# A change to a kernel

A Trainium2 kernel in raw Bass. Each change is traced through the code before it is run; then its result is given, and at the end why.

## The inputs

From the reference program:

~~~python
kernel_name = 'mk_decoder_preln_d2_seqx_r8_0bd736'
~~~

The reference program's inputs, by name, type and shape:

~~~text
x: float32 [16, 256, 128]
ctx_512: float32 [16, 64, 64]
L0_attn_in_proj_w: float32 [512, 128]
L0_attn_conv_w: float32 [256, 1, 4]
L0_attn_conv_b: float32 [256]
L0_attn_x_proj_w: float32 [40, 256]
L0_attn_dt_proj_w: float32 [256, 8]
L0_attn_dt_proj_b: float32 [256]
L0_attn_A_log: float32 [256, 16]
L0_attn_D: float32 [256]
L0_attn_out_proj_w: float32 [128, 256]
L0_attn_gate_w: float32 [8, 128]
L0_attn_w1: float32 [8, 512, 128]
L0_attn_w2: float32 [8, 128, 512]
L0_xattn_Wk: float32 [128, 128]
L0_xattn_bk: float32 [128]
L0_xattn_Wq: float32 [128, 128]
L0_xattn_bq: float32 [128]
L0_xattn_Wv: float32 [128, 128]
L0_xattn_bv: float32 [128]
L0_xattn_Wck: float32 [64, 128]
L0_xattn_bck: float32 [128]
L0_xattn_Wcq: float32 [128, 128]
L0_xattn_bcq: float32 [128]
L0_xattn_Wcv: float32 [64, 128]
L0_xattn_bcv: float32 [128]
L0_xattn_Wp: float32 [128, 128]
L0_xattn_bp: float32 [128]
L0_ffn_clip_x: float32 [1]
L0_ffn_clip_down: float32 [1]
L0_ffn_w_gate: float32 [352, 128]
L0_ffn_w_up: float32 [352, 128]
L0_ffn_w_down: float32 [128, 352]
L1_attn_w_in: float32 [128, 128]
L1_attn_w_out: float32 [128, 128]
L1_attn_w_gate: float32 [128, 128]
L1_attn_b_gate: float32 [128]
L1_attn_log_decay: float32 [64]
L1_attn_frequency: float32 [64]
L1_attn_coupling: float32 [4, 16, 16]
L1_attn_w_mlp1: float32 [512, 128]
L1_attn_b_mlp1: float32 [512]
L1_attn_w_mlp2: float32 [128, 512]
L1_attn_b_mlp2: float32 [128]
L1_attn_ln1_g: float32 [128]
L1_attn_ln1_b: float32 [128]
L1_attn_ln2_g: float32 [128]
L1_attn_ln2_b: float32 [128]
L1_xattn_ln1_g: float32 [128]
L1_xattn_ln1_b: float32 [128]
L1_xattn_ln2_g: float32 [128]
L1_xattn_ln2_b: float32 [128]
L1_xattn_a1_wq: float32 [16, 128, 32]
L1_xattn_a1_wk: float32 [16, 128, 32]
L1_xattn_a1_wv: float32 [16, 128, 32]
L1_xattn_a1_li1_w: float32 [512, 128]
L1_xattn_a1_li1_b: float32 [128]
L1_xattn_a1_lnx_g: float32 [128]
L1_xattn_a1_lnx_b: float32 [128]
L1_xattn_a1_lny_g: float32 [128]
L1_xattn_a1_lny_b: float32 [128]
L1_xattn_a1_ln3_g: float32 [128]
L1_xattn_a1_ln3_b: float32 [128]
L1_xattn_a1_li2_w: float32 [128, 512]
L1_xattn_a1_li2_b: float32 [512]
L1_xattn_a1_li3_w: float32 [512, 128]
L1_xattn_a1_li3_b: float32 [128]
L1_xattn_a2_wq: float32 [16, 128, 32]
L1_xattn_a2_wk: float32 [16, 64, 32]
L1_xattn_a2_wv: float32 [16, 64, 32]
L1_xattn_a2_li1_w: float32 [512, 128]
L1_xattn_a2_li1_b: float32 [128]
L1_xattn_a2_lnx_g: float32 [128]
L1_xattn_a2_lnx_b: float32 [128]
L1_xattn_a2_lny_g: float32 [64]
L1_xattn_a2_lny_b: float32 [64]
L1_xattn_a2_ln3_g: float32 [128]
L1_xattn_a2_ln3_b: float32 [128]
L1_xattn_a2_li2_w: float32 [128, 512]
L1_xattn_a2_li2_b: float32 [512]
L1_xattn_a2_li3_w: float32 [512, 128]
L1_xattn_a2_li3_b: float32 [128]
L1_ffn_Wr: float32 [8, 128]
L1_ffn_W1: float32 [8, 512, 128]
L1_ffn_W2: float32 [8, 128, 256]
~~~

## The kernel

This version passes the check below. Parts that the changes do not touch are left out, as marked.

~~~python
import itertools
import math
from contextlib import ExitStack
import concourse.bass as bass
from concourse import mybir
F32 = mybir.dt.float32
BF16 = mybir.dt.bfloat16
I32 = mybir.dt.int32
U32 = mybir.dt.uint32
ACT = mybir.ActivationFunctionType
ALU = mybir.AluOpType
AX_X = mybir.AxisListType.X
P = 128
NB, L = 16, 256
NT = NB * L // P
TB = L // P
C = 128
EPS = 1e-5
# ... lines 19 to 21 left out
def wait(eng, sem, value):
    if isinstance(value, int) and value <= 0:
        return
    eng.wait_ge(sem, value)
def turns(eng, n, first=1, last=0):
    for t in range(min(first, n)):
        yield t
    if n - last > first:
        with eng.Fori(first, n - last) as t:
            yield t
    for t in range(max(first, n - last), n):
        yield t
class Steps:
    def __init__(self, eng, sem):
        self.eng, self.sem = eng, sem
        self.base, self.n = 0, 0
        self.turn, self.per_turn, self.origin, self.peeled = None, None, None, 0
    def begin(self, turn):
        if isinstance(turn, int):
            if self.origin is None:
                self.base += self.n
            else:
                assert self.n == self.per_turn or self.n == 0, (self.n, self.per_turn)
                self.base = self.origin + turn * self.per_turn if not isinstance(self.turn, int) else self.base + self.n
            self.peeled = turn + 1
        else:
            if self.origin is None:
                self.per_turn = self.n
                self.base += self.n
                self.origin = self.base - self.peeled * self.per_turn
            assert self.n == self.per_turn, (self.n, self.per_turn)
            self.base = self.origin + turn * self.per_turn
        self.turn, self.n = turn, 0
    def done(self, ins):
        self.n += 1
        ins.then_inc(self.sem, 1)
    def sync(self):
        self.eng.wait_ge(self.sem, self.base + self.n)
    def do(self, ins):
        self.done(ins)
        self.sync()
    def hold(self, cell):
        self.sync()
        self.done(self.eng.tensor_tensor(cell[:, 1:2], cell[:, 0:1], cell[:, 0:1], ALU.add))
# ... lines 66 to 73 left out
    def sb(self, name, shape, dt=F32):
        return self.ctx.enter_context(self.nc.sbuf_tensor(self.prefix + name, shape, dt))
    def ps(self, name, shape, dt=F32):
# ... lines 77 to 84 left out
class Norm:
    def __init__(self, sc, tag, tiles):
        self.tiles = tiles
        self.stat = sc.sb(tag + "stat", [P, tiles, 8])
        self.rstd = sc.sb(tag + "rstd", [P, tiles, 1])
        self.power = sc.sb(tag + "power", [P, tiles, 1])
        self.var = sc.sb(tag + "var", [P, tiles, 1])
        self.cell = sc.sb(tag + "cell", [P, 2])
        self.var_ready = sc.sem(tag + "var_ready")
        self.rstd_ready = sc.sem(tag + "rstd_ready")
        self.power_ready = sc.sem(tag + "power_ready")
    def setup(self, pool):
        pool.memset(self.power[:], -0.5).then_inc(self.power_ready, 1)
        pool.memset(self.cell[:], 0.0).then_inc(self.power_ready, 1)
        pool.wait_ge(self.power_ready, 2)
    def root(self, nc, pool, turn):
        pool.wait_ge(self.var_ready, turn + 1)
        nc.gpsimd.tensor_tensor(self.rstd[:], self.var[:], self.power[:], ALU.pow).then_inc(self.rstd_ready, 1)
    def rows(self, nc, ve, st, turn, src, dst):
        self.stats(nc, ve, st, turn, src)
        self.scaled(nc, ve, st, turn, src, dst)
    def stats(self, nc, ve, st, turn, src):
        if isinstance(turn, int) and turn == 0:
            ve.wait_ge(self.power_ready, 2)
        st.hold(self.cell)
        for t in range(self.tiles):
            st.done(nc.vector.bn_stats(self.stat[:, t, 0:6], src(t)))
        st.hold(self.cell)
        for t in range(self.tiles):
            st.done(nc.vector.bn_aggr(self.stat[:, t, 6:8], self.stat[:, t, 0:6]))
        st.sync()
        nc.vector.tensor_scalar(self.var[:], self.stat[:, :, 7:8], EPS, None, ALU.add).then_inc(self.var_ready, 1)
    def scaled(self, nc, ve, st, turn, src, dst):
        ve.wait_ge(self.rstd_ready, turn + 1)
        for t in range(self.tiles):
            st.done(nc.vector.tensor_scalar(dst(t), src(t), self.stat[:, t, 6:7], self.rstd[:, t, 0:1],
                                            ALU.subtract, ALU.mult))
# ... lines 122 to 127 left out
    eng.affine_select(out=ident, in_=ident, compare_op=ALU.not_equal, fill=1.0, base=0,
                      pattern=[[-1, ident.shape[-1]]], channel_multiplier=1).then_inc(sem, 1)
# ... lines 130 to 153 left out
    def __init__(self, sc, ring=NT):
# ... lines 155 to 163 left out
        for k, row in enumerate((self.first[:, i, :], self.second[:, i % self.ring, :])):
            nc.gpsimd.indirect_dma_start(xs, bass.IndirectOffsetOnAxis(self.idx[:, k, i:i + 1], 0), row, None).then_inc(self.sent, 16)
def mamba(nc, xres, rt, ident, dram, mtag, store):
    NS, GN = 16, 4
    NG = NS // GN
    TAPS = 4
# ... lines 170 to 177 left out
    with ExitStack() as ctx:
        sc = Scope(nc, ctx, "s1_")
# ... lines 180 to 192 left out
        norm = Norm(sc, "n_", TB)
        stat = sc.sb("stat", [P, NT, 8])
        var = sc.sb("var", [P, NT, 1])
        nmean = sc.sb("nmean", [P, NT])
        dd = sc.sb("dd", [P, 2, P])
        cell = sc.sb("cell", [P, 2])
        h = sc.sb("h", [P, TB, C])
        xn = [sc.sb(f"xn{s}", [P, TB, C]) for s in range(2)]
        shift = sc.sb("shift", [P, TB])
# ... lines 202 to 207 left out
        bc = sc.sb("bc", [32, L])
# ... lines 209 to 229 left out
        before = sc.sb("before", [P, P])
# ... lines 231 to 233 left out
        both = sc.sb("both", [P, T, E])
# ... lines 235 to 243 left out
        rest, seek = (spent[:, T * E * k:T * E * (k + 1)].rearrange("p (t e) -> p t e", e=E) for k in range(2))
# ... lines 245 to 259 left out
        turnP, outP = resP[:, 0, :], endsP[:, 1, :].rearrange("p (g c) -> p g c", g=TB)
# ... lines 261 to 267 left out
        S = {n: sc.sem(n) for n in names}
        block = ctx.enter_context(nc.Block())
        def rows(buf, t):
            return buf[:, TB * t:TB * t + TB, :] if isinstance(t, int) else buf[:, bass.ds(t * TB, TB), :]
        def cols(buf, t):
            return buf[:, TB * t:TB * t + TB] if isinstance(t, int) else buf[:, bass.ds(t * TB, TB)]
        def row(buf, t, g):
            i = t * TB + g
            return buf[:, i, :] if isinstance(i, int) else buf[:, bass.ds(i, 1), :]
# ... lines 277 to 287 left out
        def _(sp):
            pairs = [(conv[:, k, :], dram["s1_conv"][k:k + 1, :].to_broadcast([P, 256])) for k in range(TAPS)]
# ... lines 290 to 296 left out
        def _(pool):
# ... lines 298 to 305 left out
            def front(t):
# ... lines 307 to 310 left out
                rstd = norm.rstd[:, :, 0]
                nc.gpsimd.tensor_tensor(shift[:], cols(nmean, t), rstd, ALU.mult).then_inc(S["shifts"], 1)
# ... lines 313 to 396 left out
        def _(ac):
            def norm_in(t):
                ac.wait_ge(S["shifts"], t + 1)
                wait(ac, S["grown"], t)
                for g in range(TB):
                    ins = nc.scalar.activation(h[:, g, :], row2(xres, t, g), ACT.Identity, bias=shift[:, g:g + 1],
                                               scale=norm.rstd[:, g, :])
# ... lines 404 to 432 left out
            def shares(lump):
                mine = first12[:, lump * T:lump * T + T, :]
# ... lines 435 to 441 left out
            def turn_in(t):
                ac.wait_ge(S["turned"], t + 1)
                wait(ac, S["projected"], 2 * t)
                nc.scalar.activation(xnT[:, TAPS - 1:], turnP, ACT.Copy).then_inc(S["xnT_ready"], 1)
# ... lines 446 to 688 left out
        def _(ve):
# ... lines 690 to 700 left out
                nc.vector.tensor_scalar(var[:, lo:hi], stat[:, lo:hi, 7:8], EPS, None, ALU.add).then_inc(S["means"], 1)
                nc.vector.tensor_scalar(nmean[:, lo:hi], stat[:, lo:hi, 6], -1.0, None, ALU.mult).then_inc(S["means"], 1)
# ... lines 703 to 713 left out
            nc.vector.tensor_scalar(aneg[:], aneg[:], -1.0, None, ALU.mult).then_inc(S["setup"], 1)
# ... lines 715 to 746 left out
            def choose(lump):
# ... lines 748 to 751 left out
                mine = lgs[:, lump * T:lump * T + T, :]
# ... lines 753 to 818 left out
def mlp(nc, xres, ident, dram, tag, src, dst):
    G = 4
    N = NT // G
    W = G * P
    H = 4
    with ExitStack() as ctx:
        sc = Scope(nc, ctx, tag)
# ... lines 826 to 830 left out
        norm = Norm(sc, "n_", G)
        xn = [sc.sb(f"xn{s}", [P, G, C]) for s in range(2)]
# ... lines 833 to 835 left out
        turnP = sc.ps("turnP", [P, W])
        outP = [sc.ps(f"outP{s}", [P, G, C]) for s in range(2)]
        hidP = [sc.ps(f"hidP{s}", [P, W]) for s in range(4)]
        names = ("front_loaded", "loaded", "step", "tail_step", "xn_ready", "turned", "xT_ready", "hidden", "acted", "out", "out_used")
        S = {n: sc.sem(n) for n in names}
        block = ctx.enter_context(nc.Block())
        def row(buf, t, g):
            i = t * G + g
            return buf[:, i, :] if isinstance(i, int) else buf[:, bass.ds(i, 1), :]
        def rows(buf, t):
            return buf[:, G * t:G * t + G, :] if isinstance(t, int) else buf[:, bass.ds(t * G, G), :]
# ... lines 847 to 865 left out
        def _(ac):
            def turn_in(t, s):
                ac.wait_ge(S["turned"], t + 1)
                wait(ac, S["hidden"], (t - 1) * H)
                nc.scalar.activation(xT[s][:], turnP[:], ACT.Identity, scale=ln[:, 0:1], bias=ln[:, 1:2]
                                     ).then_inc(S["xT_ready"], 1)
# ... lines 872 to 874 left out
            for t, s in groups(ac):
# ... lines 876 to 878 left out
                for c in range(H):
                    ac.wait_ge(S["hidden"], t * H + c + 1)
                    nc.scalar.activation(act[s][:, c, :], hidP[c][:], ACT.Gelu, bias=b1[:, c:c + 1]).then_inc(S["acted"], 1)
        @block.tensor
        def _(pe):
            pe.wait_ge(S["front_loaded"], 32)
            def turn(t, s):
                pe.wait_ge(S["xn_ready"], t + 1)
                wait(pe, S["xT_ready"], t)
                for g in range(G):
                    ins = nc.tensor.transpose(turnP[:, g * P:(g + 1) * P], xn[s][:, g, :], ident[:])
                ins.then_inc(S["turned"], 1)
            def hid(t, s):
# ... lines 892 to 895 left out
            def out(t, s):
                wait(pe, S["out_used"], t - 1)
# ... lines 898 to 913 left out
        def _(ve):
            st = Steps(ve, S["step"])
            def front(t, s):
                wait(ve, S["turned"], t - 1)
                norm.rows(nc, ve, st, t, lambda g: row(src, t, g), lambda g: xn[s][:, g, :])
                st.sync()
                nc.vector.tensor_copy(seen[:], xn[s][:, 0, 0:1]).then_inc(S["xn_ready"], 1)
            def carry(t):
                mine = rows(dst, t)
                st.do(nc.vector.tensor_tensor(mine, mine, rows(src, t), ALU.add))
                st.done(nc.vector.tensor_tensor(mine, mine, b2[:].unsqueeze(1).to_broadcast([P, G, C]), ALU.add))
            def take(t, s):
                ve.wait_ge(S["out"], t + 1)
                st.sync()
                nc.vector.tensor_tensor(rows(dst, t), rows(dst, t), outP[s][:], ALU.add).then_inc(S["out_used"], 1)
# ... lines 929 to 942 left out
def mlp_route(nc, xres, ident, dram, tag, mtag, src, rt, store):
    G = 4
    N = NT // G
    W = G * P
# ... lines 947 to 953 left out
    with ExitStack() as ctx:
        sc = Scope(nc, ctx, tag)
# ... lines 956 to 961 left out
        norm = Norm(sc, "n_", G)
        rnorm = Norm(sc, "r_", G)
        xn = [sc.sb(f"xn{s}", [P, G, C]) for s in range(2)]
# ... lines 965 to 970 left out
        before = sc.sb("before", [P, P])
# ... lines 972 to 974 left out
        rest = sc.sb("rest", [P, G, E])
        seek = sc.sb("seek", [P, G, E])
        hot = sc.sb("hot", [P, 2, G, E])
        both = sc.sb("both", [P, G, E])
# ... lines 979 to 992 left out
        turnP = sc.ps("turnP", [P, W])
        outP = [sc.ps(f"outP{s}", [P, G, C]) for s in range(2)]
# ... lines 995 to 998 left out
        S = {n: sc.sem(n) for n in names}
        block = ctx.enter_context(nc.Block())
        def rows(buf, t):
            return buf[:, G * t:G * t + G, :]
# ... lines 1003 to 1010 left out
        def _(pool):
# ... lines 1012 to 1017 left out
            for k, row in enumerate((first, second)):
                pool.iota(row[:, :, C], pattern=[[1, NT]], base=CAP * k, channel_multiplier=NT, **exact).then_inc(S["consts"], 1)
# ... lines 1020 to 1042 left out
        def _(ac):
            def turn_in(t):
                ac.wait_ge(S["turned"], t + 1)
                wait(ac, S["hidden"], (t - 1) * H)
                nc.scalar.activation(xT[t % 2][:], turnP[:], ACT.Identity, scale=ln[:, 0:1], bias=ln[:, 1:2]
                                     ).then_inc(S["xT_ready"], 1)
# ... lines 1049 to 1051 left out
            for t in range(N + 4):
                if t < N:
                    wait(ac, S["out"], t - 1)
                    for c in range(H):
                        ac.wait_ge(S["hidden"], t * H + c + 1)
                        nc.scalar.activation(act[t % 2][:, c, :], hidP[c][:], ACT.Gelu, bias=b1[:, c:c + 1]).then_inc(S["acted"], 1)
# ... lines 1058 to 1073 left out
        def _(pe):
            pe.wait_ge(S["front_loaded"], 32)
            def turn(t):
                pe.wait_ge(S["xn_ready"], t + 1)
                wait(pe, S["xT_ready"], t)
                for g in range(G):
                    ins = nc.tensor.transpose(turnP[:, g * P:(g + 1) * P], xn[t % 2][:, g, :], ident[:])
                ins.then_inc(S["turned"], 1)
            def hid(t):
# ... lines 1083 to 1086 left out
            def out(t):
                wait(pe, S["out_used"], t - 1)
# ... lines 1089 to 1133 left out
        def _(ve):
# ... lines 1135 to 1138 left out
            def front(t):
                norm.scaled(nc, ve, st, t, lambda g: tile(src, t, g), lambda g: xn[t % 2][:, g, :])
                st.sync()
                nc.vector.tensor_copy(seen[:], xn[t % 2][:, 0, 0:1]).then_inc(S["xn_ready"], 1)
            def carry(t):
                mine = rows(xres, t)
                st.do(nc.vector.tensor_tensor(mine, mine, rows(src, t), ALU.add))
                st.done(nc.vector.tensor_tensor(mine, mine, b2[:].unsqueeze(1).to_broadcast([P, G, C]), ALU.add))
            def take(t):
                ve.wait_ge(S["out"], t + 1)
                st.sync()
                nc.vector.tensor_tensor(rows(xres, t), rows(xres, t), outP[t % 2][:], ALU.add).then_inc(S["out_used"], 1)
            def choose(r):
# ... lines 1152 to 1164 left out
                nc.vector.tensor_tensor(both[:], hot[:, 0], hot[:, 1], ALU.add).then_inc(S["chosen"], 1)
# ... lines 1166 to 1181 left out
            for t in range(N + 4):
# ... lines 1183 to 1188 left out
                if of(t, 1):
                    ve.wait_ge(S["out_used"], t)
# ... lines 1191 to 1197 left out
                if t + 2 < N:
                    ve.wait_ge(S["turned"], t + 1)
# ... lines 1200 to 1218 left out
class Prepare:
# ... lines 1220 to 1222 left out
        self.norm = Norm(sc, "n_", TB)
# ... lines 1224 to 1228 left out
    def row(self, buf, b, g):
        i = b * TB + g
        return buf[:, i, :] if isinstance(i, int) else buf[:, bass.ds(i, 1), :]
    def rows(self, buf, b):
        return buf[:, TB * b:TB * b + TB, :] if isinstance(b, int) else buf[:, bass.ds(b * TB, TB), :]
# ... lines 1234 to 1236 left out
    def step(self, ve, st, b, k):
        nc, last = self.nc, k == self.norms
        if k > 0:
# ... lines 1240 to 1242 left out
            if self.affine and k == self.norms - 1:
                wide = lambda i: self.gain[:, i, :].unsqueeze(1).to_broadcast([P, TB, C])
                mine = self.rows(self.dst, b)
# ... lines 1246 to 1253 left out
        else:
            st.sync()
            nc.vector.tensor_copy(self.seen[:], self.norm.rstd[:, 0, :]).then_inc(self.hat_ready, 1)
def attend_self(nc, ident, dram, tag, hat, base, dst, kind, D, ln, bias, src, affine=None, twice=False):
# ... lines 1258 to 1268 left out
    with ExitStack() as ctx:
        sc = Scope(nc, ctx, tag)
# ... lines 1271 to 1281 left out
        ident16 = sc.sb("ident16", [P, P], BF16)
# ... lines 1283 to 1285 left out
        cell = sc.sb("cell", [P, 2])
        xqT = sc.sb("xqT", [P, L])
# ... lines 1288 to 1308 left out
        S = {n: sc.sem(n) for n in names}
# ... lines 1310 to 1313 left out
        def rows(buf, t):
            return buf[:, TB * t:TB * t + TB, :] if isinstance(t, int) else buf[:, bass.ds(t * TB, TB), :]
# ... lines 1316 to 1402 left out
        def _(ac):
            ac.wait_ge(S["loaded"], LOADED)
            if kind == "causal":
                nc.scalar.activation(ident16[:], ident[:], ACT.Copy).then_inc(S["ident16_ready"], 1)
            if bias:
                nc.scalar.activation(bqs[:], bq[:], ACT.Copy, scale=SCALE).then_inc(S["bias_ready"], 1)
# ... lines 1409 to 1452 left out
            def exps(t, s, p):
                i = p % 2
                n = t * PAIRS + p
                wait(ac, S["turned"], n - 1)
# ... lines 1457 to 1486 left out
        def _(pe):
# ... lines 1488 to 1552 left out
            def turn(t, s, p):
                i = p % 2
                pe.wait_ge(S["exped"], t * PAIRS + p + 1)
                wait(pe, S["probT_ready"], t * PAIRS + p)
                for h in range(2):
                    for m, a in enumerate(BLOCKS):
                        ins = nc.tensor.transpose(probP[:, h, m * P:m * P + P], prob[i][:, h, a:a + P], ident[:])
                ins.then_inc(S["turned"], 1)
            def pv(t, s, quad):
# ... lines 1562 to 1570 left out
                for x in range(2):
                    kt = SHARED if x == 0 else 1 - SHARED
                    a, b = (0, L) if x == 0 else lone
                    for j in range(4):
                        at_v = (4 * quad + j) * 32
                        mine = probT[(2 * quad + j // 2) % 4]
# ... lines 1577 to 1608 left out
        def _(ve):
# ... lines 1610 to 1625 left out
            def turn_out(t, s, p):
                i = p % 4
                ve.wait_ge(S["turned"], t * PAIRS + p + 1)
# ... lines 1629 to 1682 left out
def attend_cross(nc, ident, dram, tag, hat, base, dst, D, ln, bias, ctx_ln, affine=None, add_to=None):
# ... lines 1684 to 1692 left out
    with ExitStack() as ctx:
        sc = Scope(nc, ctx, tag)
# ... lines 1695 to 1706 left out
        cell = sc.sb("cell", [P, 2])
        xqT = sc.sb("xqT", [P, L])
# ... lines 1709 to 1737 left out
        S = {n: sc.sem(n) for n in names}
# ... lines 1739 to 1742 left out
        def rows(buf, t):
            return buf[:, TB * t:TB * t + TB, :] if isinstance(t, int) else buf[:, bass.ds(t * TB, TB), :]
# ... lines 1745 to 1779 left out
        def _(pool):
# ... lines 1781 to 1799 left out
            def stage_in(t, s):
# ... lines 1801 to 1807 left out
                nc.gpsimd.tensor_copy(y[s][:], src.unsqueeze(1).to_broadcast([KEYS, 2, KEYS])).then_inc(S["y_ready"], 1)
# ... lines 1809 to 1856 left out
        def _(ac):
            ac.wait_ge(S["loaded"], LOADED)
            if bias:
                nc.scalar.activation(bqs[:], bq[:], ACT.Copy, scale=SCALE).then_inc(S["bias_ready"], 1)
# ... lines 1861 to 1900 left out
            def exps(t, s, u):
                i = u % 2
                n = t * U + u
                wait(ac, S["turned"], n - 1)
# ... lines 1905 to 1907 left out
            def turn_out(t, s, u):
                i = u % 2
                ac.wait_ge(S["turned"], t * U + u + 1)
# ... lines 1911 to 1937 left out
        def _(pe):
# ... lines 1939 to 1946 left out
            def make(n, b, s):
# ... lines 1948 to 1960 left out
                elif n == "K":
                    pe.wait_ge(S["y_ready"], b + 1)
                    for c in range(OT):
                        ins = nc.tensor.matmul(itemB[:, c * KEYS:c * KEYS + KEYS], wk[:, c, :], y[s][:, 0, :], start=True, stop=True)
                elif n == "V":
                    pe.wait_ge(S["y_ready"], b + 1)
# ... lines 1967 to 1990 left out
            def turn(t, s, u):
                i = u % 2
                pe.wait_ge(S["exped"], t * U + u + 1)
                wait(pe, S["probT_ready"], t * U + u - 1)
                for jp in range(2):
                    for r in range(TB):
                        ins = nc.tensor.transpose(probP[i][:, jp, r * P:r * P + P], prob[i][:, r * L + jp * P:r * L + jp * P + P], ident[:])
                ins.then_inc(S["turned"], 1)
# ... lines 1999 to 2031 left out
        def _(ve):
# ... lines 2033 to 2044 left out
            def maxes(t, s, u):
# ... lines 2046 to 2049 left out
                nc.vector.tensor_reduce(nmax[:, i, :], groups(scoreP[i][:]), AX_X, ALU.max).then_inc(S["maxed"], 1)
# ... lines 2051 to 2054 left out
            def sums(t, s, u):
# ... lines 2056 to 2059 left out
                nc.vector.tensor_reduce(den[s][:, :, 4 * u:4 * u + 4], prob[i][:].rearrange("p (r j k) -> p r j k", r=2, k=KEYS),
                                        AX_X, ALU.add).then_inc(S["densed"], 1)
# ... lines 2062 to 2065 left out
            def take(n, b, s):
# ... lines 2067 to 2069 left out
                if n == "L":
                    nc.vector.tensor_tensor(rows(dst, b), rows(base, b), itemA[:, 0:TB * P].rearrange("p (g c) -> p g c", g=TB),
                                            ALU.add).then_inc(used["L"], 1)
                    if not bias:
# ... lines 2074 to 2088 left out
            for t, s in batches(ve):
                st.begin(t)
# ... lines 2091 to 2105 left out
            wait(ve, S["biased"], 0 if bias else NB)
def heads32(w, np):
    out = np.zeros((w.shape[0], 16, 32), w.dtype)
    out[:, :, 0:8] = w.reshape(w.shape[0], 16, 8)
    return out.reshape(w.shape[0], 4, P)
# ... lines 2111 to 2127 left out
        attend_cross(nc, ident, dram, "s2c_", hat, xres, xres, 8, False, True, False)
def layout3(i, np):
    return {"s3_wg": i["L0_ffn_w_gate"], "s3_wu": i["L0_ffn_w_up"], "s3_wd": i["L0_ffn_w_down"],
            "s3_clip": np.concatenate([i["L0_ffn_clip_x"], i["L0_ffn_clip_down"]]).reshape(1, 2)}
def stage3(nc, xres, ident, dram):
    I = 352
    MC = [P, P, I - 2 * P]
# ... lines 2135 to 2140 stand in the diff
    with ExitStack() as ctx:
        sc = Scope(nc, ctx, "s3_")
        wgu = sc.sb("wgu", [P, 2, NC, C])
        wd = sc.sb("wd", [P, I])
        clip = sc.sb("clip", [P, 2])
        sig = sc.sb("sig", [P, 2])
        wmax = sc.sb("wmax", [P, 2 * NC + 1])
        wscale = sc.sb("wscale", [P, 2 * NC + 1])
        winv = sc.sb("winv", [P, 2 * NC + 1])
        wguq = sc.sb("wguq", [P, 2, NC, C], BF16)
        wdq = sc.sb("wdq", [P, I], BF16)
        wguT = sc.sb("wguT", [P, 2, NC, P], BF16)
        wdT = sc.sb("wdT", [P, NC, C], BF16)
        ident16 = sc.sb("ident16", [P, P], BF16)
# ... lines 2155 to 2164 stand in the diff
        inv = sc.sb("inv", [P, 2])
        guscale = sc.sb("guscale", [P, 2 * NC])
        hid = sc.sb("hid", [P, NC, NT * P])
        silu = sc.sb("silu", [P, NC, W])
        hmaxs = sc.sb("hmaxs", [P, N * NC])
        hmax = sc.sb("hmax", [P, 1])
        hall = sc.sb("hall", [P, 1])
        hq = [sc.sb(f"hq{s}", [P, NC, W], BF16) for s in range(2)]
        y = sc.sb("y", [P, W])
        gateP = sc.ps("gateP", [P, NC, W])
        upP = sc.ps("upP", [P, NC, W])
        turnP = [sc.ps(f"turnP{s}", [P, 2 * W], BF16) for s in range(2)]
# ... lines 2177 to 2196 stand in the diff
        def _(sp):
            sp.wait_ge(S["filled"], 2)
            cut = lambda w: w[0:2 * P, :].rearrange("(c p) h -> p c h", p=P)
            load_all(sp, S["loaded"],
                     [(wgu[:, 0, 0:2, :], cut(dram["s3_wg"])), (wgu[:, 1, 0:2, :], cut(dram["s3_wu"])),
                      (wgu[0:MC[2], 0, 2, :], dram["s3_wg"][2 * P:I, :]),
                      (wgu[0:MC[2], 1, 2, :], dram["s3_wu"][2 * P:I, :]),
                      (wd[:], dram["s3_wd"]), (clip[:], dram["s3_clip"].to_broadcast([P, 2]))])
        @block.gpsimd
# ... lines 2206 to 2214 stand in the diff
            nc.gpsimd.partition_all_reduce(hall[:], hmax[:], P, bass.bass_isa.ReduceOp.max).then_inc(S["hall_ready"], 1)
# ... lines 2216 to 2221 stand in the diff
            nc.scalar.activation(wguT[:].rearrange("p a c f -> p (a c f)"), turnP[0][:, 0:2 * NC * P], ACT.Copy
                                 ).then_inc(S["wT"], 1)
            ac.wait_ge(S["w_turned"], 2)
            for c in range(NC):
                ins = nc.scalar.activation(wdT[0:MC[c], c, :], turnP[1][0:MC[c], c * P:(c + 1) * P], ACT.Copy)
# ... lines 2227 to 2241 stand in the diff
            pe.wait_ge(S["w_q"], 1)
            for a in range(2):
                for c in range(NC):
                    ins = nc.tensor.transpose(turnP[0][:, (a * NC + c) * P:(a * NC + c + 1) * P], wguq[:, a, c, :], ident16[:])
            ins.then_inc(S["w_turned"], 1)
            for c, m in enumerate(MC):
                ins = nc.tensor.transpose(turnP[1][0:m, c * P:(c + 1) * P], wdq[:, c * P:c * P + m], ident16[:])
            ins.then_inc(S["w_turned"], 1)
# ... lines 2250 to 2264 stand in the diff
                                     ).then_inc(S["gate"], 1)
# ... lines 2266 to 2272 stand in the diff
                    for c, m in enumerate(MC):
                        ins = nc.tensor.matmul(outP[s][:, g * C:(g + 1) * C], hq[s][0:m, c, g * P:(g + 1) * P], wdT[0:m, c, :],
                                               start=(c == 0), stop=(c == NC - 1))
                ins.then_inc(S["out"], 1)
        @block.vector
# ... lines 2278 to 2284 stand in the diff
                                            apply_absolute_value=True))
            st.do(nc.vector.tensor_reduce(wmax[:, 2 * NC:], wd[:], AX_X, ALU.max, apply_absolute_value=True))
            st.do(nc.vector.tensor_scalar(wscale[:], wmax[:], 1.0 / QMAX, None, ALU.mult))
            st.do(nc.vector.reciprocal(winv[:], wscale[:]))
            for a in range(2):
                for c in range(NC):
                    st.done(nc.vector.tensor_scalar(wgu[:, a, c, :], wgu[:, a, c, :], winv[:, a * NC + c:a * NC + c + 1], QMAX,
                                                    ALU.mult, ALU.min))
            st.done(nc.vector.tensor_scalar(wd[:], wd[:], winv[:, 2 * NC:], QMAX, ALU.mult, ALU.min))
            st.sync()
            for b in (wgu, wd):
                st.done(nc.vector.tensor_scalar(b[:], b[:], -QMAX - 1.0, ROUND, ALU.max, ALU.add))
            st.sync()
            st.done(nc.vector.tensor_scalar(wguq[:], wgu[:], -ROUND, None, ALU.add))
# ... lines 2299 to 2311 stand in the diff
            ve.wait_ge(S["xall_ready"], 1)
# ... lines 2313 to 2360 stand in the diff
            "s4_bg": np.tile(g("b_gate").reshape(1, 1, C), (1, 4, 1)), "s4_ld": g("log_decay").reshape(64, 1), "s4_fr": g("frequency").reshape(64, 1),
            "s4_cpl": g("coupling"), "s4_w1": g("w_mlp1").T.reshape(C, 4, P), "s4_b1": g("b_mlp1").reshape(4, P).T,
            "s4_w2": g("w_mlp2").T.reshape(4, P, C).transpose(1, 0, 2), "s4_b2": g("b_mlp2").reshape(1, C),
            "s4_ln": np.stack([g("ln1_g"), g("ln1_b"), g("ln2_g"), g("ln2_b")], axis=1)}
def stage4(nc, xres, ident, dram):
    K = 64
    G = 4
    N = NT // G
    W = G * P
# ... lines 2370 to 2374 left out
    ROUND = 1.5 * 2.0 ** 23
# ... lines 2376 to 2378 left out
    with ExitStack() as ctx:
        sc = Scope(nc, ctx, "s4_")
# ... lines 2381 to 2396 left out
        power = sc.sb("power", [K, K])
# ... lines 2398 to 2400 left out
        turn = sc.sb("turn", [K, 2, K])
# ... lines 2402 to 2406 left out
        cell = sc.sb("cell", [P, 2])
        seen = sc.sb("seen", [P, 1])
        stat = [sc.sb(f"stat{s}", [P, G, 8]) for s in range(2)]
        var = [sc.sb(f"var{s}", [P, G]) for s in range(2)]
# ... lines 2411 to 2416 left out
        xn = [sc.sb(f"xn{s}", [P, G, C]) for s in range(2)]
# ... lines 2418 to 2425 left out
        turnP = sc.ps("turnP", [P, W])
        hP = sc.ps("hP", [P, W])
        outP = sc.ps("outP", [P, W])
# ... lines 2429 to 2431 left out
        turns_to, betas_to, gates_to = (turnP, hidP[0]), (outP, moreP), (hP, hidP[1])
        hid_to = (hidP[0], hidP[1], moreP)
        names = ("ln_loaded", "front_loaded", "wave_loaded", "loaded", "blocks", "zeroed", "consts", "ones_ready", "powers", "mag_ready",
                 "magp_ready", "ang_ready", "trig_ready", "table_ready", "table_out", "mats_ready", "hand_ready", "weff_mm",
                 "weff_ready", "step", "back_step", "pool_step", "var_ready", "rs_ready", "xn_ready", "turned", "xT_ready",
                 "beta_mm", "beta_ready", "gate_mm", "gate_ready", "states", "states_out", "staged", "cturned", "cT_ready", "h_mm",
                 "x1_ready", "var2_ready", "rstd2_ready", "n2_ready", "n2_turned", "x2T_ready", "hidden", "acted", "out", "out_used")
        S = {n: sc.sem(n) for n in names}
        scratch = nc.dram_tensor("s4_scratch", (3, K, 2 * K), F32, kind="Internal").ap()
        block = ctx.enter_context(nc.Block())
        def rows(buf, t):
            return buf[:, G * t:G * t + G, :]
# ... lines 2444 to 2465 left out
        def _(pool):
# ... lines 2467 to 2469 left out
            pool.memset(eps[:], EPS).then_inc(S["consts"], 1)
            pool.memset(cell[:], 0.0).then_inc(S["consts"], 1)
# ... lines 2472 to 2478 left out
            def roots(t):
                s = t % 2
                pool.wait_ge(S["var_ready"], t + 1)
                wait(pool, S["xn_ready"], t - 1)
# ... lines 2483 to 2489 left out
            def powers(part):
                pool.wait_ge(S["mag_ready"], 1)
                cols = slice(16 * part, 16 * part + 16)
# ... lines 2493 to 2510 left out
            for t in range(N):
# ... lines 2512 to 2514 left out
                nc.gpsimd.tensor_tensor(ra[0][:], var[0][:], half[:], ALU.pow).then_inc(S["rstd2_ready"], 1)
        @block.scalar
        def _(ac):
# ... lines 2518 to 2522 left out
            def turn_in(t):
                ac.wait_ge(S["turned"], t + 1)
                wait(ac, S["gate_mm"], t - 1)
                nc.scalar.activation(xT[t % 2][:], turns_to[t % 2][:], ACT.Identity, scale=ln[:, 0:1], bias=ln[:, 1:2]
                                     ).then_inc(S["xT_ready"], 1)
# ... lines 2528 to 2537 left out
            nc.scalar.activation(weff[:], turnP[0:K, 0:2 * C].rearrange("k (a c) -> k a c", a=2), ACT.Copy).then_inc(S["weff_ready"], 1)
# ... lines 2539 to 2568 left out
        def _(pe):
# ... lines 2570 to 2572 left out
            def turn(t):
                pe.wait_ge(S["xn_ready"], t + 1)
                wait(pe, S["xT_ready"], t - 1)
                for g in range(G):
                    ins = nc.tensor.transpose(turns_to[t % 2][:, g * P:(g + 1) * P], xn[t % 2][:, g, :], ident[:])
                ins.then_inc(S["turned"], 1)
# ... lines 2579 to 2638 left out
            def out(t):
                pe.wait_ge(S["acted"], t * H + H)
                wait(pe, S["out_used"], t)
# ... lines 2642 to 2669 left out
        def _(ve):
# ... lines 2671 to 2674 left out
            def stats(step, s, src, done):
# ... lines 2676 to 2682 left out
                nc.vector.tensor_scalar(var[s][:], stat[s][:, :, 7], EPS, None, ALU.add).then_inc(done, 1)
            def scaled(t):
                s = t % 2
                ve.wait_ge(S["rs_ready"], t + 1)
                wait(ve, S["turned"], t - 1)
# ... lines 2688 to 2691 left out
                nc.vector.tensor_copy(seen[:], xn[s][:, 0, 0:1]).then_inc(S["xn_ready"], 1)
# ... lines 2693 to 2730 left out
            rest = Steps(ve, S["back_step"])
# ... lines 2732 to 2734 left out
            ve.wait_ge(S["turned"], N)
            st.sync()
            def front(t):
                mine = rows(xres, t)
# ... lines 2739 to 2745 left out
            def scaled2(t):
# ... lines 2747 to 2752 left out
                nc.vector.tensor_copy(seen[:], xn[s][:, 0, 0:1]).then_inc(S["n2_ready"], 1)
            def take(t):
                ve.wait_ge(S["out"], t + 1)
                rest.sync()
                nc.vector.tensor_tensor(rows(xres, t), rows(xres, t), tiled(outP), ALU.add).then_inc(S["out_used"], 1)
# ... lines 2758 to 2792 left out
def sparse(nc, xres, ident, dram, tag, glu, store, src=None, rt=None, final=None):
    G = 4
    N = NT // G
    E = 8
    HK = 2 if glu else 4
    D = C + 2
    BIG = 3.0e38
    R = 2
    W = R * P
# ... lines 2802 to 2804 left out
    with ExitStack() as ctx:
        sc = Scope(nc, ctx, tag)
# ... lines 2807 to 2809 left out
        norm = Norm(sc, "n_", G) if src is None and rt is None else None
        row = None if rt else sc.sb("row", [P, 2, NT, D])
        if not rt:
            xnT = [sc.sb(f"xnT{s}", [P, G * P]) for s in range(2)]
            col = sc.sb("col", [P, NT, E])
            before = sc.sb("before", [P, P])
# ... lines 2816 to 2821 left out
            rest = sc.sb("rest", [P, NT, E])
            seek = sc.sb("seek", [P, NT, E])
            hot = [sc.sb(f"hot{k}", [P, NT, E]) for k in range(2)]
            both = sc.sb("both", [P, NT, E])
# ... lines 2826 to 2852 left out
        turnP = [sc.ps(f"turnP{s}", [P, G * P]) for s in range(2)]
# ... lines 2854 to 2859 left out
        S = {n: sc.sem(n) for n in names}
# ... lines 2861 to 2864 left out
        def rows(buf, t, g):
            i = t * G + g
            return buf[:, i, :] if isinstance(i, int) else buf[:, bass.ds(i, 1), :]
# ... lines 2868 to 2877 left out
        def _(sp):
# ... lines 2879 to 2892 left out
            for j, s, q, first, last in tiles(sp):
                wait(sp, S["scaled"], j - B + 1)
                r = sp.value_load(entry(map_row, j), min_val=0, max_val=E * CAP + E * W - W)
                sp.dma_start(xin[s][:], xs[bass.ds(r, W), :].rearrange("(p r) c -> p r c", p=P)).then_inc(came[s], 16)
# ... lines 2897 to 2956 left out
        def _(ve):
# ... lines 2958 to 2966 left out
            def route():
# ... lines 2968 to 2984 left out
                nc.vector.tensor_tensor(both[:], hot[0][:], hot[1][:], ALU.add).then_inc(S["chosen"], 1)
# ... lines 2986 to 3003 left out
                nc.vector.tensor_copy(row[:, 0, :, C + 1], share[:, :, 0]).then_inc(S["shares"], 1)
# ... lines 3005 to 3021 left out
            def turn_in(j, s, q):
                ve.wait_ge(S["xT_turned"], j + 1)
                wait(ve, S["hidden"], j - 1)
                nc.vector.tensor_copy(xT[s % 2][:], turnP[s % 2][:, 0:W]).then_inc(S["xT_ready"], 1)
# ... lines 3026 to 3031 left out
            def scale(j, s, q):
# ... lines 3033 to 3070 left out
        def _(ac):
            for j in turns(ac, 0 if rt else N // 2):
                for s in range(2):
                    t = j * 2 + s
                    ac.wait_ge(S["turned"], t + 1)
                    wait(ac, S["logits"], t - 1)
                    nc.scalar.activation(xnT[s][:], turnP[s][:], ACT.Copy).then_inc(S["xnT_ready"], 1)
# ... lines 3078 to 3091 left out
        def route(pe):
            pe.wait_ge(S["weights"], 16)
            for t in range(N):
# ... lines 3095 to 3099 left out
                ins.then_inc(S["turned"], 1)
# ... lines 3101 to 3108 left out
            nc.tensor.matmul(gateP[:, 1], ones[:], both[:], start=True, stop=True).then_inc(S["ranked"], 1)
        @block.tensor
        def _(pe):
            if not rt:
                route(pe)
            def turn(j, s, q):
                pe.wait_ge(came[s], 48 * q + 48)
                wait(pe, S["xT_ready"], j - 1)
                for i in range(R):
                    ins = nc.tensor.transpose(turnP[s % 2][:, i * P:i * P + P], xin[s][:, i, 0:C], ident[:])
                ins.then_inc(S["xT_turned"], 1)
            def hid(j, s):
# ... lines 3121 to 3145 left out
        sc = Scope(nc, ctx, "s5_")
# ... lines 3147 to 3178 left out
        sc = Scope(nc, ctx, "")
        xres = sc.sb("xres", [P, NT, C])
# ... lines 3181 to 3219 left out
~~~

## The check

Each version is built for the chip and then run in the instruction-level simulator with its race detector on. The run must end, and the outputs must be finite and agree with the reference within bounds. A version can fail by a data race, a semaphore race, a deadlock, NaN or inf, wrong values, a read of memory that it has not written, or a refusal by the build. The simulator fills memory that was never written with NaN and refuses most reads of bytes that still belong to an earlier tile.

## Change 1, to the kernel above

~~~diff
--- before.py
+++ after.py
@@ -2135,6 +2135,8 @@
     NC = len(MC)
     G = 4
     N = NT // G
+    Q = 8
+    NQ = NT // Q
     W = G * P
     QMAX = 127.0
     ROUND = 1.5 * 2.0 ** 23
@@ -2155,10 +2157,17 @@
         ones = sc.sb("ones", [P, P])
         diag = sc.sb("diag", [P, P])
         wdrow = sc.sb("wdrow", [P, C])
-        norm = Norm(sc, "n_", G)
+        stat = sc.sb("stat", [P, NT, 8])
+        var = sc.sb("var", [P, NT])
+        nmean = sc.sb("nmean", [P, NT])
+        power = sc.sb("power", [P, Q])
+        rstd = sc.sb("rstd", [P, NT])
+        shift = sc.sb("shift", [P, NT])
+        cell = sc.sb("cell", [P, 2])
         xn = sc.sb("xn", [P, NT, C])
         xq = sc.sb("xq", [P, 2 * G, C], BF16)
         xqT = sc.sb("xqT", [P, NT * P], BF16)
+        xmaxs = sc.sb("xmaxs", [P, NQ])
         xmax = sc.sb("xmax", [P, 1])
         xall = sc.sb("xall", [P, 1])
         scale = sc.sb("scale", [P, 2])
@@ -2177,20 +2186,13 @@
         outP = [gateP[:, s, :] for s in range(2)]
         names = ("loaded", "filled", "flat", "step", "w_q", "w_turned", "wT", "sig_ready", "xmax_ready", "xall_ready",
                  "xq_ready", "turned", "xqT_ready", "diag_ready", "wdrow_turned", "wdrow_ready", "gate", "up", "silu_ready",
-                 "hid_ready", "hmax_ready", "hall_ready", "hq_ready", "out", "out_used", "id16", "y_ready")
+                 "hid_ready", "hmax_ready", "hall_ready", "hq_ready", "out", "out_used", "id16", "flattened", "means", "rstd_ready", "shifts", "xn_ready", "quant", "y_ready", "x_ready")
         S = {n: sc.sem(n) for n in names}
         block = ctx.enter_context(nc.Block())
-        def pairs(eng):
-            for j in turns(eng, N // 2):
-                for s in range(2):
-                    yield 2 * j + s, s
         def rows(buf, t, n=G):
-            return buf[:, n * t:n * t + n, :] if isinstance(t, int) else buf[:, bass.ds(t * n, n), :]
-        def row(buf, t, g):
-            i = t * G + g
-            return buf[:, i, :] if isinstance(i, int) else buf[:, bass.ds(i, 1), :]
+            return buf[:, n * t:n * t + n, :]
         def cols(ap, t):
-            return ap[..., t * W:t * W + W] if isinstance(t, int) else ap[..., bass.ds(t * W, W)]
+            return ap[..., t * W:t * W + W]
         xqs = [xq[:, s * G:s * G + G, :] for s in range(2)]
         LOADS = 6
         @block.sync
@@ -2206,9 +2208,16 @@
         def _(pool):
             pool.memset(wgu[:, :, 2, :], 1.0).then_inc(S["filled"], 1)
             pool.memset(ones[:], 1.0).then_inc(S["filled"], 1)
-            norm.setup(pool)
-            for t in turns(pool, N):
-                norm.root(nc, pool, t)
+            pool.memset(cell[:], 0.0).then_inc(S["flattened"], 1)
+            pool.memset(power[:], -0.5).then_inc(S["flattened"], 1)
+            pool.memset(hmaxs[:], 0.0).then_inc(S["flattened"], 1)
+            pool.wait_ge(S["flattened"], 3)
+            for q in range(NQ):
+                mine = slice(q * Q, q * Q + Q)
+                pool.wait_ge(S["means"], 2 * q + 2)
+                nc.gpsimd.tensor_tensor(rstd[:, mine], var[:, mine], power[:], ALU.pow).then_inc(S["rstd_ready"], 1)
+                pool.wait_ge(S["rstd_ready"], q + 1)
+                nc.gpsimd.tensor_tensor(shift[:, mine], nmean[:, mine], rstd[:, mine], ALU.mult).then_inc(S["shifts"], 1)
             pool.wait_ge(S["xmax_ready"], 1)
             nc.gpsimd.partition_all_reduce(xall[:], xmax[:], P, bass.bass_isa.ReduceOp.max).then_inc(S["xall_ready"], 1)
             pool.wait_ge(S["hmax_ready"], 1)
@@ -2216,6 +2225,12 @@
         @block.scalar
         def _(ac):
             nc.scalar.activation(ident16[:], ident[:], ACT.Copy).then_inc(S["id16"], 1)
+            for q in range(NQ):
+                ac.wait_ge(S["shifts"], q + 1)
+                for i in range(q * Q, q * Q + Q):
+                    ins = nc.scalar.activation(xn[:, i, :], xres[:, i, :], ACT.Identity, bias=shift[:, i:i + 1],
+                                               scale=rstd[:, i:i + 1])
+                ins.then_inc(S["xn_ready"], 1)
             ac.wait_ge(S["loaded"], 16 * LOADS)
             nc.scalar.activation(sig[:], clip[:], ACT.Sigmoid).then_inc(S["sig_ready"], 1)
             ac.wait_ge(S["w_turned"], 1)
@@ -2227,15 +2242,24 @@
             ins.then_inc(S["wT"], 1)
             ac.wait_ge(S["wdrow_turned"], 1)
             nc.scalar.activation(wdrow[:], upP[:, 0, 0:C], ACT.Copy).then_inc(S["wdrow_ready"], 1)
-            for t, s in pairs(ac):
+            def turn_in(t):
                 ac.wait_ge(S["turned"], t + 1)
-                nc.scalar.activation(cols(xqT[:], t), turnP[s][:, 0:W], ACT.Copy).then_inc(S["xqT_ready"], 1)
-            for t in turns(ac, N):
+                nc.scalar.activation(cols(xqT[:], t), turnP[t % 2][:, 0:W], ACT.Copy).then_inc(S["xqT_ready"], 1)
+            turn_in(0)
+            for t in range(N):
+                if t + 1 < N:
+                    turn_in(t + 1)
                 for c, m in enumerate(MC):
                     ac.wait_ge(S["gate"], t * NC + c + 1)
                     wait(ac, S["hid_ready"], (t - 1) * NC + c + 1)
                     nc.scalar.activation(silu[0:m, c, :], gateP[0:m, c, :], ACT.Silu, scale=guscale[0:m, c:c + 1]
                                          ).then_inc(S["silu_ready"], 1)
+            for t in range(N):
+                ac.wait_ge(S["quant"], t + 1)
+                wait(ac, S["out"], t - 1)
+                for c, m in enumerate(MC):
+                    ins = nc.scalar.activation(hq[t % 2][0:m, c, :], cols(hid[0:m, c, :], t), ACT.Copy, bias=-ROUND)
+                ins.then_inc(S["hq_ready"], 1)
         @block.tensor
         def _(pe):
             pe.wait_ge(S["id16"], 1)
@@ -2250,15 +2274,18 @@
             pe.wait_ge(S["diag_ready"], 1)
             nc.tensor.matmul(upP[:, 0, 0:C], ones[:], diag[:], start=True, stop=True).then_inc(S["wdrow_turned"], 1)
             pe.wait_ge(S["wT"], 2)
-            for t, s in pairs(pe):
+            def turn(t):
                 pe.wait_ge(S["xq_ready"], t + 1)
                 wait(pe, S["xqT_ready"], t - 1)
                 for g in range(G):
-                    ins = nc.tensor.transpose(turnP[s][:, g * P:(g + 1) * P], xqs[s][:, g, :], ident16[:])
+                    ins = nc.tensor.transpose(turnP[t % 2][:, g * P:(g + 1) * P], xqs[t % 2][:, g, :], ident16[:])
                 ins.then_inc(S["turned"], 1)
-            pe.wait_ge(S["xqT_ready"], N)
+            turn(0)
             pe.wait_ge(S["wdrow_ready"], 1)
-            for t in turns(pe, N):
+            for t in range(N):
+                if t + 1 < N:
+                    turn(t + 1)
+                pe.wait_ge(S["xqT_ready"], t + 1)
                 for c, m in enumerate(MC):
                     wait(pe, S["silu_ready"], (t - 1) * NC + c + 1)
                     nc.tensor.matmul(gateP[0:m, c, :], wguT[:, 0, c, 0:m], cols(xqT[:], t), start=True, stop=True
@@ -2266,7 +2293,8 @@
                     wait(pe, S["hid_ready"], (t - 1) * NC + c + 1)
                     nc.tensor.matmul(upP[0:m, c, :], wguT[:, 1, c, 0:m], cols(xqT[:], t), start=True, stop=True
                                      ).then_inc(S["up"], 1)
-            for t, s in pairs(pe):
+            for t in range(N):
+                s = t % 2
                 pe.wait_ge(S["hq_ready"], t + 1)
                 wait(pe, S["out_used"], t - 1)
                 for g in range(G):
@@ -2278,7 +2306,18 @@
         def _(ve):
             st = Steps(ve, S["step"])
             st.begin(0)
-            bc = lambda ap, shape: ap.to_broadcast(shape)
+            ve.wait_ge(S["flattened"], 3)
+            for q in range(NQ):
+                mine = slice(q * Q, q * Q + Q)
+                st.hold(cell)
+                for i in range(q * Q, q * Q + Q):
+                    st.done(nc.vector.bn_stats(stat[:, i, 0:6], xres[:, i, :]))
+                st.hold(cell)
+                for i in range(q * Q, q * Q + Q):
+                    st.done(nc.vector.bn_aggr(stat[:, i, 6:8], stat[:, i, 0:6]))
+                st.sync()
+                nc.vector.tensor_scalar(var[:, mine], stat[:, mine, 7], EPS, None, ALU.add).then_inc(S["means"], 1)
+                nc.vector.tensor_scalar(nmean[:, mine], stat[:, mine, 6], -1.0, None, ALU.mult).then_inc(S["means"], 1)
             ve.wait_ge(S["loaded"], 16 * LOADS)
             ve.wait_ge(S["filled"], 2)
             st.done(nc.vector.tensor_reduce(wmax[:, 0:2 * NC], wgu[:].rearrange("p a c h -> p (a c) h"), AX_X, ALU.max,
@@ -2299,13 +2338,12 @@
             nc.vector.tensor_scalar(wdq[:], wd[:], -ROUND, None, ALU.add).then_inc(S["w_q"], 1)
             st.sync()
             nc.vector.tensor_scalar(diag[:], ident[:], wscale[:, 2 * NC:], None, ALU.mult).then_inc(S["diag_ready"], 1)
-            for t in turns(ve, N):
-                st.begin(t)
-                norm.rows(nc, ve, st, t, lambda g: row(xres, t, g), lambda g: row(xn, t, g))
-            st.begin(N)
+            for q in range(NQ):
+                ve.wait_ge(S["xn_ready"], q + 1)
+                st.done(nc.vector.tensor_reduce(xmaxs[:, q:q + 1], rows(xn, q, Q), mybir.AxisListType.XY, ALU.max,
+                                                apply_absolute_value=True))
             st.sync()
-            nc.vector.tensor_reduce(xmax[:], xn[:], mybir.AxisListType.XY, ALU.max, apply_absolute_value=True
-                                    ).then_inc(S["xmax_ready"], 1)
+            nc.vector.tensor_reduce(xmax[:], xmaxs[:], AX_X, ALU.max).then_inc(S["xmax_ready"], 1)
             def scales(k, everywhere):
                 st.do(nc.vector.tensor_scalar(scale[:, k:k + 1], everywhere[:], sig[:, k:k + 1], 1.0 / QMAX, ALU.mult, ALU.mult))
                 st.do(nc.vector.reciprocal(inv[:, k:k + 1], scale[:, k:k + 1]))
@@ -2313,48 +2351,56 @@
             ve.wait_ge(S["sig_ready"], 1)
             scales(0, xall)
             st.do(nc.vector.tensor_scalar(guscale[:], wscale[:, 0:2 * NC], scale[:, 0:1], None, ALU.mult))
-            st.do(nc.vector.tensor_scalar(xn[:], xn[:], inv[:, 0:1], QMAX, ALU.mult, ALU.min))
-            st.do(nc.vector.tensor_scalar(xn[:], xn[:], -QMAX - 1.0, ROUND, ALU.max, ALU.add))
-            for t, s in pairs(ve):
-                wait(ve, S["turned"], t - 1)
-                nc.vector.tensor_scalar(xqs[s], rows(xn, t), -ROUND, None, ALU.add).then_inc(S["xq_ready"], 1)
-            for t in turns(ve, N):
+            for q in range(N // 2):
+                both = rows(xn, q, 2 * G)
+                st.do(nc.vector.tensor_scalar(both, both, inv[:, 0:1], QMAX, ALU.mult, ALU.min))
+                st.do(nc.vector.tensor_scalar(both, both, -QMAX - 1.0, ROUND, ALU.max, ALU.add))
+                for t in (2 * q, 2 * q + 1):
+                    wait(ve, S["turned"], t - 1)
+                    nc.vector.tensor_scalar(xqs[t % 2], rows(xn, t), -ROUND, None, ALU.add).then_inc(S["xq_ready"], 1)
+            def sizes(t):
+                ve.wait_ge(S["hid_ready"], t * NC + NC)
+                for c, m in enumerate(MC):
+                    st.done(nc.vector.tensor_reduce(hmaxs[0:m, t * NC + c:t * NC + c + 1], cols(hid[0:m, c, :], t), AX_X, ALU.max,
+                                                    apply_absolute_value=True))
+            for t in range(N):
                 for c, m in enumerate(MC):
                     ve.wait_ge(S["up"], t * NC + c + 1)
                     ve.wait_ge(S["silu_ready"], t * NC + c + 1)
                     nc.vector.scalar_tensor_tensor(out=cols(hid[0:m, c, :], t), in0=upP[0:m, c, :],
                                                    scalar=guscale[0:m, NC + c:NC + c + 1], in1=silu[0:m, c, :],
                                                    op0=ALU.mult, op1=ALU.mult).then_inc(S["hid_ready"], 1)
-            ve.wait_ge(S["hid_ready"], N * NC)
-            for c, m in enumerate(MC):
-                st.done(nc.vector.tensor_reduce(hmaxs[0:m, c:c + 1], hid[0:m, c, :], AX_X, ALU.max, apply_absolute_value=True))
-            st.done(nc.vector.memset(hmaxs[MC[2]:P, 2:3], 0.0))
+                if t:
+                    sizes(t - 1)
+            sizes(N - 1)
             st.sync()
-            nc.vector.tensor_reduce(hmax[:], hmaxs[:, 0:NC], AX_X, ALU.max).then_inc(S["hmax_ready"], 1)
+            nc.vector.tensor_reduce(hmax[:], hmaxs[:], AX_X, ALU.max).then_inc(S["hmax_ready"], 1)
             ve.wait_ge(S["hall_ready"], 1)
             scales(1, hall)
             ve.wait_ge(S["wdrow_ready"], 1)
             st.do(nc.vector.tensor_scalar(wdrow[:], wdrow[:], scale[:, 1:2], None, ALU.mult))
-            rest = Steps(ve, S["y_ready"])
-            for t, s in pairs(ve):
-                rest.begin(t)
+            def quant(t):
                 for c, m in enumerate(MC):
-                    rest.done(nc.vector.tensor_scalar(cols(hid[0:m, c, :], t), cols(hid[0:m, c, :], t), inv[0:m, 1:2], QMAX,
-                                                      ALU.mult, ALU.min))
-                rest.sync()
+                    st.done(nc.vector.tensor_scalar(cols(hid[0:m, c, :], t), cols(hid[0:m, c, :], t), inv[0:m, 1:2], QMAX,
+                                                    ALU.mult, ALU.min))
+                st.sync()
                 for c, m in enumerate(MC):
-                    rest.done(nc.vector.tensor_scalar(cols(hid[0:m, c, :], t), cols(hid[0:m, c, :], t), -QMAX - 1.0, ROUND,
-                                                      ALU.max, ALU.add))
-                rest.sync()
-                wait(ve, S["out"], t - 1)
-                for c, m in enumerate(MC):
-                    ins = nc.vector.tensor_scalar(hq[s][0:m, c, :], cols(hid[0:m, c, :], t), -ROUND, None, ALU.add)
-                ins.then_inc(S["hq_ready"], 1)
+                    ins = nc.vector.tensor_scalar(cols(hid[0:m, c, :], t), cols(hid[0:m, c, :], t), -QMAX - 1.0, ROUND,
+                                                  ALU.max, ALU.add)
+                ins.then_inc(S["quant"], 1)
+            def add(t):
                 ve.wait_ge(S["out"], t + 1)
-                nc.vector.tensor_tensor(y[:].rearrange("p (g c) -> p g c", g=G), outP[s].rearrange("p (g c) -> p g c", g=G),
+                wait(ve, S["x_ready"], t)
+                nc.vector.tensor_tensor(y[:].rearrange("p (g c) -> p g c", g=G), outP[t % 2].rearrange("p (g c) -> p g c", g=G),
                                         wdrow[:].unsqueeze(1).to_broadcast([P, G, C]), ALU.mult).then_inc(S["out_used"], 1)
                 ve.wait_ge(S["out_used"], t + 1)
-                rest.do(nc.vector.tensor_tensor(rows(xres, t), rows(xres, t), y[:].rearrange("p (g c) -> p g c", g=G), ALU.add))
+                nc.vector.tensor_tensor(rows(xres, t), rows(xres, t), y[:].rearrange("p (g c) -> p g c", g=G), ALU.add
+                                        ).then_inc(S["x_ready"], 1)
+            quant(0)
+            for t in range(N):
+                if t + 1 < N:
+                    quant(t + 1)
+                add(t)
 def layout4(i, np):
     g = lambda n: i["L1_attn_" + n]
     return {"s4_win": g("w_in").T, "s4_wout": g("w_out").T.reshape(2, 64, C).transpose(1, 0, 2), "s4_wg": g("w_gate").T,
~~~

### Trace

1. Diff in order.
 - Constants: Q=8, NQ=4 are added (NT=32, G=4, N=8, NC=3, W=512).
 - SBUF: `Norm` gives way to `stat`, `var`, `nmean`, `power`, `rstd`, `shift`, `cell`, `xmaxs`.
 - Semaphores: `flattened`, `means`, `rstd_ready`, `shifts`, `xn_ready`, `quant`, `x_ready` are added; `rows` and `cols` become static.
 - Pool: three memsets (`cell`, `power`, `hmaxs`), then four pow/mult pairs.
 - ScalarE: `xn` written from `xres`; `turn_in(t+1)` interleaved with Silu; `hq` written from `hid`.
 - PE: `turn(t+1)` interleaved with the gate/up matmuls; static out loop.
 - VectorE: grouped statistics; grouped max into `xmaxs`; grouped quantisation into `xqs`; hid products with `sizes`; `quant`/`add` pipeline.

2. Statistics. Is `cell` read before it is written? VectorE opens with `ve.wait_ge(S["flattened"], 3)`, and the three memsets give exactly 3. For q=0, bn_stats writes `stat[:, 0..7, 0:6]`, `st.hold(cell)` syncs on them, bn_aggr writes 6:8, and `st.sync()` precedes `var` and `nmean`. For q=3 the rows are 24..31. Each group adds two to `means`, so Pool's waits are 2, 4, 6, 8. Operands are [P,8] on all sides. This closes.

3. Pool and ScalarE normalisation. `rstd` is waited on (`rstd_ready`, q+1) before `shift` reads it. ScalarE waits `shifts` q+1, which also covers `rstd`, and applies rstd*x + (-mean*rstd). Its last activation in each group of eight increments `xn_ready`; the Trainium skill's page on PSUM calls the ScalarE queue strict FIFO. VectorE waits `xn_ready` q+1 before each XY max over [P,8,128]. Later writes to `xn` and `xres` by VectorE follow all four of these waits. This closes.

4. Could the start-up hang? ScalarE issues `id16` first, then needs `shifts`, which needs `means`, and VectorE makes those before it waits `loaded`. SP needs `filled` 2, from Pool's first two memsets. The weight transposes need `w_q`, which comes after the statistics. No cycle exists here.

5. Are all bytes of `hmaxs` written before the final reduce? It is [P,24]; Pool zeroes it whole, and VectorE has waited `flattened` 3. The c=2 columns receive partitions 0..95, leaving zeros in 96..127, harmless for a maximum of absolute values. This closes.

6. Quantisation against the PE loop. VectorE's order is:
 `for q in range(N // 2):` ... `for t in (2 * q, 2 * q + 1): wait(ve, S["turned"], t - 1)` ... `.then_inc(S["xq_ready"], 1)`,
 and only after all eight t does the loop with `.then_inc(S["hid_ready"], 1)` begin. The PE's order is `turn(0)`, the `wdrow_ready` wait, then for each t: `turn(t + 1)`, the `xqT_ready` wait, matmuls t. Does any turn needed by VectorE lie behind a matmul that needs `hid_ready`?

7. Run by hand.
 - VectorE t=0 and t=1: wait values -1 and 0 are skipped; `xq_ready`=2.
 - PE `turn(0)`: `xq_ready` ≥ 1 holds; `turned`=1. Loop t=0: `turn(1)`, with wait(`xqT_ready`, 0) skipped; `turned`=2.
 - VectorE t=2 needs `turned` ≥ 1, t=3 needs ≥ 2; both pass, `xq_ready`=4.
 - ScalarE `turn_in(0)`, then `turn_in(1)`: `xqT_ready`=2.
 - PE matmuls t=0: the gate wait is (0-1)*3+c+1, at most 0, skipped; the up wait likewise. `gate`=3, `up`=3. ScalarE writes Silu for t=0, `silu_ready`=3.
 - PE loop t=1: `turn(2)` needs `xq_ready` ≥ 3 and `xqT_ready` ≥ 1; both hold; `turned`=3.
 - VectorE t=4 needs `turned` ≥ 3 and passes; `xq_ready`=5. VectorE t=5 needs `turned` ≥ 4.
 - ScalarE `turn_in(2)`: `xqT_ready`=3.

8. Who makes `turned`=4? It is `turn(3)`, issued at the top of PE loop t=2, after matmuls t=1. For t=1, c=0 the gate matmul waits `silu_ready` ≥ 1, which holds. The up matmul waits `wait(pe, S["hid_ready"], (t - 1) * NC + c + 1)` = 1. `hid_ready` is incremented only by VectorE's `scalar_tensor_tensor`, which stands after the quantisation loop. VectorE is held at t=5 for `turned` ≥ 4. PE waits for VectorE and VectorE waits for PE.

9. Can something release either side? PE waits are taken in program order, so `turn(3)` cannot pass the up matmul's wait; no other instruction increments `turned` or `hid_ready`. ScalarE finishes the Silu for t=0 and, at t=1, the Silu for c=0 waits `hid_ready` ≥ 1 as well, so it stalls too. The old code avoided the meeting because PE did all eight turns before any gate matmul. The cycle is independent of timing.

10. Remaining places. `hq` in ScalarE: `quant` t+1 covers `hid` writes, and wait(`out`, t-1) protects `hq[t % 2]` (t=2 needs out 1, t=7 needs 6). `add`: `out` t+1 precedes reading `outP[t % 2]`; wait(`x_ready`, t) protects `y`; PE's wait(`out_used`, t-1) protects the bank. `sizes(t - 1)` waits `hid_ready` up to t*3, in order. No further fault appears, and none of these lines is reached.

11. Weighing. Up to the quantisation loop every access is covered by a wait. The cycle of step 8 is met on every schedule: VectorE at t=5 on `turned` ≥ 4 with `turned`=3, PE at t=1, c=0 on `hid_ready` ≥ 1 with 0. The forecast is a deadlock.

Verdict before the run: it deadlocks (chance of passing: 2 in 100).

### Result

The version deadlocked.

~~~text
DeadlockException: Deadlock detected!
simulate(): machine quiescent with 20 timeline(s) still parked — deadlock:
  core 0 I-12346: parked on SemWait { wait: SyncWait { sync_type: semaphore, id: 124, ant_name: Some("s3_hmax_ready"), wait_mode: sem_ge_imm, wait_value: Some(1), wait_reg: None }, receive_overhead_ns: 35 }
  core 0 I-12410: parked on SemWait { wait: SyncWait { sync_type: semaphore, id: 123, ant_name: Some("s3_hid_ready"), wait_mode: sem_ge_imm, wait_value: Some(1), wait_reg: None }, receive_overhead_ns: 8 }
  core 0 I-12563: parked on SemWait { wait: SyncWait { sync_type: semaphore, id: 123, ant_name: Some("s3_hid_ready"), wait_mode: sem_ge_imm, wait_value: Some(1), wait_reg: None }, receive_overhead_ns: 29 }
  core 0 I-12948: parked on SemWait { wait: SyncWait { sync_type: semaphore, id: 115, ant_name: Some("s3_turned"), wait_mode: sem_ge_imm, wait_value: Some(4), wait_reg: None }, receive_overhead_ns: 7 }
[cut]
~~~

## Trying a fix

Step 8 found it: `s3_turned` at 4 is VectorE's wait for t=5; the two parked `s3_hid_ready` waits at 1 are those of PE and ScalarE, as step 9 adds. `s3_hmax_ready` is Pool downstream. The repair must let VectorE form products between quantisation pairs.

~~~diff
--- before.py
+++ after.py
@@ -2352,5 +2352,5 @@
             scales(0, xall)
             st.do(nc.vector.tensor_scalar(guscale[:], wscale[:, 0:2 * NC], scale[:, 0:1], None, ALU.mult))
-            for q in range(N // 2):
+            def quantise(q):
                 both = rows(xn, q, 2 * G)
                 st.do(nc.vector.tensor_scalar(both, both, inv[:, 0:1], QMAX, ALU.mult, ALU.min))
@@ -2364,5 +2364,8 @@
                     st.done(nc.vector.tensor_reduce(hmaxs[0:m, t * NC + c:t * NC + c + 1], cols(hid[0:m, c, :], t), AX_X, ALU.max,
                                                     apply_absolute_value=True))
+            quantise(0)
             for t in range(N):
+                if t % 2 == 0 and t + 2 < N:
+                    quantise(t // 2 + 1)
                 for c, m in enumerate(MC):
                     ve.wait_ge(S["up"], t * NC + c + 1)
~~~

Before products t=2, VectorE waits `turned` 4; `turn(3)` then needs only products 0. Before t=4 it waits for 6; `turn(5)` needs only products 2. Each product t finds `xq_ready` at least t+2, as `turn(t + 1)` needs. All eight `xq` writes keep their order and counts, and no space is added. What remains is the previously unreached tail: the biased Copy into `hq`, and the last `x_ready` increment, which nothing waits for. Chance of passing: 88 in 100.

The patched version passed the check.

The run confirms that the count closes and that the tail past the old hang passes; it was not run on a chip. The patch cures the fault and keeps both `xqs` slots, giving up only the unbroken quantisation loop. "Each product t finds `xq_ready` at least t+2" is false at t=7: the count is 8, and no `turn(8)` exists. "The repair must let VectorE form products between quantisation pairs" is too strict: PE could also make its turns ahead of the matmuls and ScalarE its `turn_in` copies ahead of the Silus, both together, as the code did before the change, or `xqs` could have more slots. Which engines own the parked waits agrees with the printed code.

## Why change 1 failed

A wait that protects a reused slot closes only if the release does not stand behind work that the waiting engine has yet to do. The rule comes from the code: each engine takes its waits in program order, and no other instruction increments either semaphore, so a chip would hang too (not run). Before the change, PE made all eight turns ahead of any gate matmul.

The trace in hindsight. The forecast was right. Steps 6 to 9 decided it, step 8 most. Recounting gives the same values: `turned` is 3 after `turn(2)`, `xq_ready` is 5, and `hid_ready` is 0. The failing run does not exercise step 10, whose lines lie past the hang; the patched version keeps them, and it passed. Steps 6 to 9 rest on printed lines.

To carry over. When one engine's loop is interleaved with work that depends on a later loop of another engine, run the reuse waits of every reused buffer through all trips after its slots have first been filled; here the third and fourth trips passed and the sixth hung. Check that the awaited increment is not behind a wait that only later work of the blocked engine can satisfy, directly or through another engine.
